# A change to a kernel

A Trainium2 kernel in raw Bass. Each change is traced through the code before it is run; then its result is given, and at the end why.

## The inputs

The reference program's inputs, by name, type and shape:

~~~text
L0_attn_inputs: float32 [32, 256, 128]
L0_attn_Wq: float32 [128, 64]
L0_attn_Wk: float32 [128, 64]
L0_attn_Wg1: float32 [128, 16]
L0_attn_Wg2: float32 [16, 64]
L0_attn_Wv: float32 [128, 128]
L0_attn_Wg: float32 [128, 128]
L0_attn_bg: float32 [128]
L0_attn_Wo: float32 [128, 128]
L0_ffn_gate_w: float32 [8, 128]
L0_ffn_w1: float32 [8, 128, 512]
L0_ffn_w2: float32 [8, 512, 128]
~~~

## The kernel

This version passes the check below. Parts that the changes do not touch are left out, as marked.

~~~python
from contextlib import ExitStack
import concourse.bass as bass
import numpy as np
from concourse import mybir
F32 = mybir.dt.float32
F32R = mybir.dt.float32r
BF16 = mybir.dt.bfloat16
I32 = mybir.dt.int32
U32 = mybir.dt.uint32
ALU = mybir.AluOpType
ACT = mybir.ActivationFunctionType
AX = mybir.AxisListType
P = 128
D = 128
# ... lines 15 to 17 left out
TOKENS = NB * L
E, F = 8, 512
# ... lines 20 to 22 left out
UNIT = 512
TL = UNIT // P
UNITS = TOKENS // UNIT
XB = 4
G = 4
TS = 256
ST = TS // P
TILES = (2 * TOKENS - E) // TS + E
REGION = TOKENS + TS
EARLY = UNITS - 3
FULL = -(-(2 * EARLY * UNIT - E * (TS - 1)) // TS)
RB = 4
DUMP = E * REGION
ROW = D + 3
F_DEST, F_EXPERT, F_DIFF = D, D + 1, D + 2
NOWHERE = 1.0e6
CG = 4
# ... lines 40 to 42 left out
class Step:
    def __init__(self, i, c, m=2):
        self.i, self.c, self.m = i, c, m
    def __add__(self, k):
        return Step(self.i, self.c + k, self.m)
    def __sub__(self, k):
        return Step(self.i, self.c - k, self.m)
    @property
    def n(self):
        return self.i * self.m + self.c
    def of(self, k):
        return self.c % k
    def turns(self, k):
        return self.i * (self.m // k) + self.c // k
    @property
    def par(self):
        return self.of(2)
    @property
    def half(self):
        return self.turns(2)
def wait(eng, sem, value):
    if isinstance(value, int) and value <= 0:
        return
    eng.wait_ge(sem, value)
def steps(eng, first, loop_from, loop_to, last, m, body):
    loop_to -= (loop_to - loop_from) % m
    for s in range(first, loop_from):
        body(Step(s // m, s % m, m), s)
    with eng.Fori(loop_from // m, loop_to // m) as i:
        for c in range(m):
            body(Step(i, c, m), None)
    for s in range(loop_to, last + 1):
        body(Step(s // m, s % m, m), s)
def has(s, k, count):
    return s is None or 0 <= s - k < count
# ... lines 78 to 80 left out
def build(nc, x, projections, setup, others, Wg2, w1, w2, out):
    with ExitStack() as ctx:
        def sb(name, shape, dt=F32):
            return ctx.enter_context(nc.sbuf_tensor(name, shape, dt))
        def sb_twice(name, rounded, shape):
            with nc.sbuf_tensor(name, shape, F32) as first:
                pass
            return first, sb(rounded, shape, F32R)
        def sem(name):
            return ctx.enter_context(nc.semaphore(name))
        rows = nc.dram_tensor("expert_rows", (DUMP + TS, ROW), F32).ap()
        ybuf = nc.dram_tensor("expert_out", (2 * TOKENS, D), F32).ap()
        ps = ctx.enter_context(nc.psum_tensor("ps", [P, 8, 512], F32))
        kbank, dbank, zbank, qbank = (ps[:, b, :] for b in range(4))
        vbank = (kbank, dbank, qbank, kbank)
        tbank, obank = ps[:, 4, :], ps[:, 5, :]
        wrows = [ps[:, 6 + t // 2, t % 2 * DE:(t % 2 + 1) * DE] for t in range(TL)]
        wbank, lbank = [w[:, 0:D] for w in wrows], [w[:, D:DE] for w in wrows]
        pbank, early_bank = obank[:, 0:TL * E], obank[:, 64:64 + E]
# ... lines 100 to 106 left out
        others_c, (cen, tri_f, iota_e, wot, wo, wogw) = columns("others_c", OTHERS)
# ... lines 108 to 111 left out
        iota_e = iota_e.rearrange("p (n e) -> p n e", e=E)
        tri_b = sb("tri_b", [P, 2, P], BF16)
# ... lines 114 to 119 left out
        w1s, w1lo = sb_twice("w1s", "w1lo", [P, E, F])
        w1hi = sb("w1hi", [P, E, F], F32R)
# ... lines 122 to 146 left out
        mask = sb("mask", [P, 2, TL + 1, E], BF16)
# ... lines 148 to 150 left out
        padrow = sb("padrow", [P, ST, ROW])
        iot_i = sb("iot_i", [P, TILES], I32)
        iot = sb("iot", [P, TILES])
        padi = sb("padi", [P, E], I32)
        cnti = sb("cnti", [P, E], I32)
# ... lines 156 to 159 left out
        tge, tgs = sb("tge", [P, FULL, E]), sb("tgs", [P, FULL, E])
        used = sb("used", [P, E])
        texp = sb("texp", [P, TILES])
        trow = sb("trow", [P, TILES])
        row_i = sb("row_i", [P, TILES], I32)
        exp_i = sb("exp_i", [P, TILES], I32)
        xl = sb("xl", [P, RB, ST, ROW])
        xb = sb("xb", [P, 2, 2, TS], F32R)
        wb1 = state_r[:, 1].rearrange("p (u a) f -> p u a f", u=2)
        hb = kv[:].rearrange("p (u a) (f t) -> p u (a f) t", u=2, f=2)
        yo = sb("yo", [P, RB, ST, D])
        fsel = sb("fsel", [P, ST])
        fth = sb("fth", [P, 2, ST])
        fwd = sb("fwd", [P, ST])
        fw = sb("fw", [P, RB, ST])
        fdst = sb("fdst", [P, RB, ST], I32)
        y0 = state[:].rearrange("p u g (t d) -> p (u g) t d", d=D)
        y1 = w1s[:].rearrange("p r (t d) -> p r t d", d=D)
        cs6 = sb("cs6", [P, CG, 6])
        cmv = sb("cmv", [P, 2, CG, 2])
        cln = sb("cln", [P, CG])
# ... lines 181 to 187 stand in the diff
        setup_dve, late_dve = sem("setup_dve"), sem("late_dve")
        pool_passed, dve_passed = sem("pool_passed"), sem("dve_passed")
        wg1t_ps = sem("wg1t_ps")
        wdec_ps = sem("wdec_ps")
        k_ps, d_ps, q_ps, z_ps, v_ps = (sem(s) for s in ("k_ps", "d_ps", "q_ps", "z_ps", "v_ps"))
        k_sb, q_sb = sem("k_sb"), sem("q_sb")
        abs_sb, sexp_sb, sln_sb, lsd_sb, dec_sb, gate_sb = (
            sem(s) for s in ("abs_sb", "sexp_sb", "sln_sb", "lsd_sb", "dec_sb", "gate_sb"))
        kv_sb, scan_sb, qst_sb = sem("kv_sb"), sem("scan_sb"), sem("qst_sb")
        o_ps, osq_sb, hss_sb, hln_sb, hrs_sb, on_sb = (
            sem(s) for s in ("o_ps", "osq_sb", "hss_sb", "hln_sb", "hrs_sb", "on_sb"))
        on_t, go_sb, wo_ps = sem("on_t"), sem("go_sb"), sem("wo_ps")
        lchain, lln_sb, lrs_sb, lsh_sb, y_sb = (
            sem(s) for s in ("lchain", "lln_sb", "lrs_sb", "lsh_sb", "y_sb"))
        w1hi_sb, w1lo_sb = sem("w1hi_sb"), sem("w1lo_sb")
        gw_ps, gw_sb, wogw_ps, diff_sb = (
            sem(s) for s in ("gw_ps", "gw_sb", "wogw_ps", "diff_sb"))
        rchain, mask_sb = sem("rchain"), sem("mask_sb")
        carry_sb, pos_ps, schain, slot_sb, field_sb, ef_sb, dest_sb = (
            sem(s) for s in ("carry_sb", "pos_ps", "schain", "slot_sb", "field_sb", "ef_sb", "dest_sb"))
        scattered = [sem("scattered0"), sem("scattered1")]
        early_sb, cnt_ps, tchain, pad_sb, table_sb, padded = (
            sem(s) for s in ("early_sb", "cnt_ps", "tchain", "pad_sb", "table_sb", "padded"))
        rows_in = [sem(f"rows_in{k}") for k in range(RB)]
        bx_ps, bx_sb, bw_sb = sem("bx_ps"), sem("bx_sb"), sem("bw_sb")
        h_ps, h_sb, yo_ps, yo_sb = (sem(s) for s in ("h_ps", "h_sb", "yo_ps", "yo_sb"))
        fth_sb, fchain, field_read = sem("fth_sb"), sem("fchain"), sem("field_read")
        returned = [sem(f"returned{k}") for k in range(RB)]
        y_in = [sem(f"y_in{k}") for k in range(RC)]
        ya_ps, yr_sb, cchain, cln_sb, crs_sb, csh_sb, co_sb, cl_sb = (
            sem(s) for s in ("ya_ps", "yr_sb", "cchain", "cln_sb", "crs_sb", "csh_sb", "co_sb", "cl_sb"))
        ysum_sb, stored = sem("ysum_sb"), sem("stored")
        CONSTS = [(setup_c[:], setup), (wg2[:], Wg2), (wx[:, WK:WG + 1, :], projections), (others_c[:], others)]
        SET_UP = 6 + G
# ... lines 222 to 227 stand in the diff
        def _(sp):
            def load_x(s, k):
                if not has(k, 0, UNITS):
                    return
                wait(sp, wo_ps, s.n - XB + 1)
                sp.dma_start(xs[:, s.of(XB)], x[bass.ds(s.n, 1)].rearrange("u p n -> (u p) n")).then_inc(x_in[s.of(XB)], 16)
            load_x(Step(0, 0, XB), 0)
            for dst, src in CONSTS:
# ... lines 236 to 242 stand in the diff
            sp.dma_start(rows[DUMP:DUMP + TS, :].rearrange("(p t) d -> p t d", p=P), padrow[:]).then_inc(dump_in, 16)
            steps(sp, XB, XB, UNITS, UNITS - 1, XB, load_x)
            def load_rows(s, k):
                if not has(k, 0, TILES):
                    return
                wait(sp, bx_ps, s.n - RB + 1)
                wait(sp, field_read, s.n - RB + 1)
                at = sp.value_load(row_i[0:1, bass.ds(s.n, 1)], min_val=0, max_val=DUMP)
                sp.dma_start(xl[:, s.of(RB)], rows[bass.ds(at, TS), :].rearrange("(p t) d -> p t d", p=P)
                             ).then_inc(rows_in[s.of(RB)], 16)
# ... lines 253 to 264 stand in the diff
            sp.wait_ge(dump_in, 16)
            sp.wait_ge(table_sb, 4)
            steps(sp, FULL, -(-FULL // RB) * RB, TILES, TILES - 1, RB, load_rows)
            for r, q in enumerate(returned):
                sp.wait_ge(q, len(range(r, TILES, RB)) * ST * 16)
            yv = ybuf.rearrange("(c p t) d -> c p (t d)", c=2, p=P)
            def load_y(s):
                if s < GROUPS:
                    wait(sp, ya_ps if s > RC else yr_sb, max(s - RC, 1) if s >= RC else 0)
                    for c, buf in enumerate((y0, y1)):
                        sp.dma_start(buf[:, s % RC].rearrange("p t d -> p (t d)"),
                                     yv[c, :, s * CG * D:(s + 1) * CG * D]).then_inc(y_in[s % RC], 16)
            def store(s):
                sp.wait_ge(co_sb, (s + 1) * (CG - 1))
                sp.wait_ge(cl_sb, s + 1)
                sp.dma_start(out[:, s * CG:(s + 1) * CG, :], yres[:, s * CG:(s + 1) * CG, 0:D]).then_inc(stored, 16)
# ... lines 281 to 285 left out
            sp.wait_ge(stored, GROUPS * 16)
        @block.gpsimd
        def _(pool):
            nc.gpsimd.memset(padrow[:, :, 0:D], 0.0).then_inc(setup_pool, 1)
# ... lines 290 to 292 left out
            nc.gpsimd.iota(iot_i[:], [[1, TILES]], base=0, channel_multiplier=0).then_inc(setup_pool, 1)
            nc.gpsimd.iota(dest_i[:], [[1, TT]], base=TOKENS // 2, channel_multiplier=TT).then_inc(setup_pool, 1)
            def scatter(s):
                pool.wait_ge(y_sb, (s + 1) * TL)
                pool.wait_ge(field_sb, s + 1)
                pool.wait_ge(ef_sb, s + 1)
                pool.wait_ge(dest_sb, 1)
                pool.wait_ge(slot_sb, s + 1)
                settle(pool)
                for t in range(TL):
                    for c in range(2):
                        m = 2 * t + c
# ... lines 305 to 310 stand in the diff
                if not has(k, 2, TILES):
                    return
                s = s - 2
                pool.wait_ge(yo_sb, (s.n + 1) * ST)
                settle(pool)
                for t in range(ST):
                    pool.indirect_dma_start(
                        out=ybuf, out_offset=bass.IndirectOffsetOnAxis(ap=fdst[:, s.of(RB), t:t + 1], axis=0),
                        in_=yo[:, s.of(RB), t, :], in_offset=None, bounds_check=2 * TOKENS - 1,
                        oob_is_err=False).then_inc(returned[s.of(RB)], 16)
            steps(pool, *SB, give_back)
            for s in range(GROUPS):
                last = yres[:, s * CG + CG - 1, 0:D]
                pool.wait_ge(csh_sb, s + 1)
                nc.gpsimd.tensor_scalar(last, last, crs[:, s % 2, CG - 1:CG], csh[:, s % 2, CG - 1:CG],
                                        ALU.mult, ALU.add).then_inc(cl_sb, 1)
        @block.scalar
        def _(act):
            nc.scalar.preload_act_table_set("natural_log_exp_and_others")
            act.wait_ge(const_in, 16 * len(CONSTS))
            def softplus_in(s, k):
# ... lines 332 to 335 left out
                nc.scalar.activation(soft[:], dbank, ACT.Abs).then_inc(abs_sb, 1)
# ... lines 337 to 343 left out
            def copy_k(s, k):
                if has(k, 0, UNITS):
                    act.wait_ge(k_ps, s.n + 1)
                    wait(act, kv_sb, (s.n - 1) * G)
                    nc.scalar.activation(ks[:, s.par], kbank, ACT.Copy, scale=DK ** -0.5).then_inc(k_sb, 1)
            def decay_exp(s, k):
# ... lines 350 to 352 left out
                wait(act, scan_sb, (s.n - 1) * G)
# ... lines 354 to 356 left out
            def gates(s, k):
                if has(k, 0, UNITS):
# ... lines 359 to 361 left out
                    nc.scalar.activation(gate[:, s.par], zbank, ACT.Silu, bias=bgc).then_inc(gate_sb, 1)
                    nc.scalar.preload_act_table_set("natural_log_exp_and_others")
            def copy_q(s, k):
                if has(k, 0, UNITS):
                    act.wait_ge(q_ps, s.n + 1)
                    wait(act, qst_sb, (s.n - 1) * G)
                    nc.scalar.activation(qs[:, s.par], qbank, ACT.Copy).then_inc(q_sb, 1)
# ... lines 369 to 382 left out
            def layer_root(s, k):
                if has(k, 0, UNITS):
                    act.wait_ge(lchain, (s.n + 1) * 8)
                    wait(act, y_sb, s.n * TL)
                    root(mv[:, :, 1], lln[:], lrs[:], eps[:, 0:1], lln_sb, lrs_sb, s.n)
            def layer_apply(s, k):
                if not has(k, 0, UNITS):
                    return
                act.wait_ge(lsh_sb, s.n + 1)
                for t in range(TL):
                    nc.scalar.activation(yres[:, bass.ds(s.n * TL + t, 1), 0:D].rearrange("p a d -> p (a d)"),
# ... lines 394 to 400 stand in the diff
                    return
                act.wait_ge(rchain, s.n * 9 + 8)
                nc.scalar.activation(yres[:, bass.ds(s.n * TL, TL), F_EXPERT], i8[:, :, 0], ACT.Copy
                                     ).then_inc(ef_sb, 1)
            act.wait_ge(setup_dve, SET_UP)
            for stage in (copy_k, softplus_in, copy_q, softplus):
                stage(Step(0, 0, XB), 0)
            def body(s, k):
                k1, k2, kn = (None,) * 3 if k is None else (k - 1, k - 2, k + 1)
                row_fields(s - 2, k2)
                decay_exp(s, k)
                square(s - 1, k1)
                layer_apply(s - 2, k2)
                head_root(s - 1, k1)
                copy_k(s + 1, kn)
# ... lines 416 to 423 stand in the diff
            last, before = Step(UNITS // XB - 1, XB - 1, XB), Step(UNITS // XB - 1, XB - 2, XB)
            row_fields(before, UNITS - 2)
            layer_apply(before, UNITS - 2)
            square(last, UNITS - 1)
            head_root(last, UNITS - 1)
            layer_root(last, UNITS - 1)
            row_fields(last, UNITS - 1)
            layer_apply(last, UNITS - 1)
            nc.scalar.preload_act_table(ACT.Silu)
            def silu(s, k):
                if not has(k, 0, TILES):
                    return
                for b in range(2):
                    act.wait_ge(h_ps, s.n * 2 + b + 1)
                    if b == 0:
                        wait(act, yo_ps, s.n - 1)
                    nc.scalar.activation(hb[:, s.par, 2 * b:2 * b + 2, :].rearrange("p f t -> p (f t)"),
                                         ps[:, 2 * s.par + b, :], ACT.Silu).then_inc(h_sb, 1)
            def weigh(s, k):
                if not has(k, 0, TILES):
# ... lines 444 to 447 left out
                wait(act, returned[s.of(RB)], s.turns(RB) * (ST * 16))
                for t in range(ST):
                    nc.scalar.activation(yo[:, s.of(RB), t, :], ps[:, 5 + s.par, t * D:(t + 1) * D], ACT.Copy,
                                         scale=fw[:, s.of(RB), t:t + 1]).then_inc(yo_sb, 1)
            def weight_tanh(s, k):
                if has(k, 0, TILES):
                    act.wait_ge(rows_in[s.of(RB)], (s.turns(RB) + 1) * 16)
                    wait(act, fchain, (s.n - 2) * 3 + 2)
                    nc.scalar.activation(fth[:, s.par], xl[:, s.of(RB), :, F_DIFF], ACT.Tanh, scale=0.5
                                         ).then_inc(fth_sb, 1)
            def bodyb(s, k):
# ... lines 459 to 480 left out
        def _(pe):
            pe.wait_ge(const_in, 16 * len(CONSTS))
            def turn(bank, src, tiles, done):
                for t in range(tiles):
                    mm = nc.tensor.transpose(bank[:, t * P:(t + 1) * P], src(t), idn)
                mm.then_inc(done, 1)
            def project(s, bank, w, done):
                nc.tensor.matmul(bank, wx[:, w, :], xs[:, s.of(XB)], start=True, stop=True).then_inc(done, 1)
            def keys(s, k):
                if has(k, 0, UNITS):
                    pe.wait_ge(x_in[s.of(XB)], (s.turns(XB) + 1) * 16)
                    wait(pe, kv_sb, s.n * G)
                    project(s, kbank, WK, k_ps)
            def decays(s, k):
                if has(k, 0, UNITS):
                    wait(pe, kv_sb, (s.n - 1) * G + 2)
                    project(s, dbank, WD, d_ps)
            def queries(s, k):
                if has(k, 0, UNITS):
                    wait(pe, kv_sb, (s.n - 1) * G + 3)
                    project(s, qbank, WQ, q_ps)
            def gate_inputs(s, k):
                if has(k, 0, UNITS):
                    wait(pe, gate_sb, s.n)
                    project(s, zbank, WG, z_ps)
            def values(s, k, g):
                if has(k, 0, UNITS):
                    free = (k_sb, lsd_sb, q_sb, kv_sb)[g]
                    pe.wait_ge(free, s.n * G + 1 if g == 3 else s.n + 1)
                    project(s, vbank[g], WV + g, v_ps)
            def heads(s, k):
                if not has(k, 0, UNITS):
                    return
                pe.wait_ge(qst_sb, (s.n + 1) * G)
# ... lines 515 to 522 left out
            def turn_o(s, k):
                if has(k, 0, UNITS):
                    pe.wait_ge(on_sb, s.n + 1)
                    wait(pe, go_sb, s.n)
                    turn(tbank, lambda t: on[:, s.par, t * P:(t + 1) * P], TL, on_t)
            def residual(s, k):
                if has(k, 0, UNITS):
                    wait(pe, y_sb, s.n * TL)
                    wait(pe, rchain, s.n * 9)
                    for t in range(TL):
                        nc.tensor.matmul(wrows[t], xs[:, s.of(XB), t * P:(t + 1) * P], idn_gw,
                                         start=(t % 2 == 0), stop=False, skip_group_check=True)
            def project_o(s, k):
                if not has(k, 0, UNITS):
                    return
                pe.wait_ge(go_sb, s.n + 1)
                for t in range(TL):
                    mm = nc.tensor.matmul(wrows[t], go[:, t * P:(t + 1) * P], wo_wogw,
                                          start=False, stop=(t % 2 == 1), skip_group_check=True)
                mm.then_inc(wo_ps, 1)
            def positions(s, k, pbank=pbank):
                if not has(k, 0, UNITS):
                    return
                pe.wait_ge(mask_sb, s.n + 1)
                wait(pe, carry_sb, s.n + 1)
                pe.wait_ge(late_dve, 3)
                if k is None or k < UNITS - 2:
                    pe.wait_ge(on_sb, s.n + 2)
                else:
                    pe.wait_ge(kv_sb, UNITS * G)
                    pe.wait_ge(schain, s.n)
                m = mask[:, s.par].rearrange("p t e -> p (t e)")
                nc.tensor.matmul(pbank, tri_b[:, 0, :], m[:, 0:TL * E], start=True, stop=False)
                nc.tensor.matmul(pbank, tri_b[:, 1, :], base_b[:].rearrange("p t e -> p (t e)"),
                                 start=False, stop=False)
                for t in range(1, TL):
                    nc.tensor.matmul(pbank[:, t * E:], tri_b[:, 1, :], m[:, 0:(TL - t) * E],
                                     start=False, stop=False)
                for t in range(TL):
                    mm = nc.tensor.matmul(pbank[:, t * E:(t + 1) * E], tri_b[:, 1, :], m[:, TL * E:],
                                          start=False, stop=(t == TL - 1))
                mm.then_inc(pos_ps, 1)
            nc.tensor.transpose(tbank[0:16, 0:P], wg1, idn).then_inc(wg1t_ps, 1)
            pe.wait_ge(setup_dve, 1)
            nc.tensor.matmul(obank[:, 0:HK], wg1t[:], wg2[:], start=True, stop=True).then_inc(wdec_ps, 1)
            nc.tensor.matmul(ps[:, 6, 0:E], tri_f[:, P:2 * P], gw, start=True, stop=True).then_inc(gw_ps, 1)
            pe.wait_ge(setup_dve, SET_UP)
            for stage in (keys, decays, gate_inputs, queries):
                stage(Step(0, 0, XB), 0)
            values(Step(0, 0, XB), 0, 0)
            pe.wait_ge(gw_sb, 1)
            nc.tensor.matmul(ps[:, 7, 0:E], wot, gw, start=True, stop=True).then_inc(wogw_ps, 1)
            pe.wait_ge(gw_sb, 2)
            def body(s, k):
                k1, k2, kn = (None,) * 3 if k is None else (k - 1, k - 2, k + 1)
# ... lines 578 to 580 left out
                residual(s - 1, k1)
                keys(s + 1, kn)
                if k2 == EARLY:
                    pe.wait_ge(carry_sb, EARLY + 1)
                    pe.wait_ge(on_sb, EARLY + 2)
                    nc.tensor.matmul(early_bank, tri_b[:, 1, :], mask[:, EARLY % 2, TL, :], start=True, stop=True)
                positions(s - 2, k2)
                turn_o(s - 1, k1)
                decays(s + 1, kn)
                values(s + 1, kn, 0)
                queries(s + 1, kn)
                project_o(s - 1, k1)
                gate_inputs(s + 1, kn)
                if k2 == EARLY:
# ... lines 595 to 616 stand in the diff
                pe.wait_ge(bx_sb, (s.n + 1) * 2)
                pe.wait_ge(bw_sb, s.n + 1)
                wait(pe, h_sb, (s.n - 1) * 2)
                for f in range(FT):
                    for m, (a, b) in enumerate(PARTS):
                        mm = nc.tensor.matmul(ps[:, 2 * s.par + f // 2, (f % 2) * TS:(f % 2 + 1) * TS],
                                              wb1[:, s.par, a, f * P:(f + 1) * P], xb[:, s.par, b, :],
                                              start=(m == 0), stop=(m == 2))
                    if f % 2:
                        mm.then_inc(h_ps, 1)
            def outputs(s, k):
                if not has(k, 0, TILES):
                    return
                e = pe.value_load(exp_i[0:1, bass.ds(s.n, 1)], min_val=0, max_val=E - 1)
                pe.wait_ge(h_sb, (s.n + 1) * 2)
                wait(pe, yo_sb, (s.n - 1) * ST)
                for t in range(ST):
                    for f in range(FT):
                        mm = nc.tensor.matmul(
                            ps[:, 5 + s.par, t * P:(t + 1) * P], hb[:, s.par, f, t * P:(t + 1) * P],
# ... lines 637 to 652 stand in the diff
                pe.wait_ge(y_in[s % RC], (s // RC + 1) * 32)
                wait(pe, yr_sb, s - 3)
                nc.tensor.matmul(bank, idn, y0[:, s % RC].rearrange("p t d -> p (t d)"), start=True, stop=False)
                nc.tensor.matmul(bank, idn, y1[:, s % RC].rearrange("p t d -> p (t d)"), start=False, stop=True
                                 ).then_inc(ya_ps, 1)
            for s in range(1, GROUPS):
                add_up(s)
        @block.vector
        def _(dve):
# ... lines 662 to 664 left out
            v.tensor_copy(wg1t[:], tbank[0:16, 0:P]).then_inc(setup_dve, 1)
            for g in range(G):
# ... lines 667 to 670 left out
            for j in range(2):
                v.tensor_copy(wx[:, WD, j * HK:(j + 1) * HK], obank[:, 0:HK]).then_inc(setup_dve, 1)
            v.memset(dec[:].rearrange("p u (b l) -> p u b l", l=L)[:, :, :, 0:1], 0.0).then_inc(setup_dve, 1)
            v.memset(eps[:, 0:1], EPS).then_inc(setup_dve, 1)
            v.memset(eps[:, 1:2], DV * EPS).then_inc(setup_dve, 1)
            def log_sigmoid_d(s, k):
                if has(k, 0, UNITS):
# ... lines 678 to 687 stand in the diff
                        dve.wait_ge(k_sb, s.n + 1)
                    dve.wait_ge(v_ps, s.n * G + g + 1)
                    wait(dve, scan_sb, (s.n - 1) * G + g + 1)
                    v.tensor_tensor(kv[:, g], vbank[g], ks[:, s.par], ALU.mult).then_inc(kv_sb, 1)
            def scan(s, k, g):
                if has(k, 0, UNITS):
                    dve.wait_ge(kv_sb, s.n * G + g + 1)
                    dve.wait_ge(dec_sb, s.n + 1)
                    wait(dve, o_ps, s.n - 1)
                    v.tensor_tensor_scan(state[:, s.par, g], dec[:, s.par], kv[:, g], 0.0,
                                         ALU.mult, ALU.add).then_inc(scan_sb, 1)
            def product(s, k, g):
# ... lines 700 to 703 left out
                dve.wait_ge(scan_sb, s.n * G + g + 1)
                v.tensor_tensor(state[:, s.par, g], qs[:, s.par], state[:, s.par, g], ALU.mult).then_inc(qst_sb, 1)
            def head_sum(s, k):
                if has(k, 0, UNITS):
                    dve.wait_ge(osq_sb, s.n + 1)
                    wait(dve, hln_sb, s.n)
                    v.tensor_reduce(hss[:], osq[:].rearrange("p (h e) -> p h e", e=DV), AX.X, ALU.add
                                    ).then_inc(hss_sb, 1)
            def head_apply(s, k):
                if has(k, 0, UNITS):
                    dve.wait_ge(hrs_sb, s.n + 1)
                    wait(dve, on_t, s.n - 1)
                    v.scalar_tensor_tensor(out=on[:, s.par].rearrange("p (h e) -> p h e", e=DV),
                                           in0=obank.rearrange("p (h e) -> p h e", e=DV), scalar=DV ** 0.5,
                                           in1=hrs[:].unsqueeze(2).to_broadcast([P, TL * H, DV]),
                                           op0=ALU.mult, op1=ALU.mult).then_inc(on_sb, 1)
            def apply_gate(s, k):
                if has(k, 0, UNITS):
                    dve.wait_ge(on_t, s.n + 1)
                    dve.wait_ge(gate_sb, s.n + 1)
                    wait(dve, wo_ps, s.n)
                    v.tensor_tensor(go[:], tbank, gate[:, s.par], ALU.mult).then_inc(go_sb, 1)
# ... lines 726 to 738 left out
            def layer_shift(s, k):
                if has(k, 0, UNITS):
                    dve.wait_ge(lrs_sb, s.n + 1)
                    wait(dve, y_sb, s.n * TL)
                    v.scalar_tensor_tensor(out=lsh[:], in0=mv[:, :, 0], scalar=-1.0, in1=lrs[:],
                                           op0=ALU.mult, op1=ALU.mult).then_inc(lsh_sb, 1)
# ... lines 745 to 752 left out
            def top_experts(s, k):
# ... lines 754 to 760 left out
                v.tensor_tensor(diff[:], m8[:, :, 1], m8[:, :, 0], ALU.subtract).then_inc(diff_sb, 1)
# ... lines 762 to 774 left out
            def masks(s, k):
# ... lines 776 to 778 left out
                v.tensor_tensor(mask[:, s.par, 0:TL], oneh[:, :, 0, :], oneh[:, :, 1, :], ALU.add).then_inc(mask_sb, 1)
            def mask_sums(s, k):
# ... lines 781 to 783 left out
                dve.wait_ge(carry_sb, s.n + 1)
                wait(dve, pos_ps, s.n)
                with nc.allow_low_precision(reason="counts up to TT are exact"):
                    v.tensor_reduce(mask[:, 1 - s.par, TL, :], mask[:, s.par].rearrange("p t e -> p e t"), AX.X,
                                    ALU.add).then_inc(carry_sb, 1)
            def slot_terms(s, k, pbank=pbank):
                if has(k, 0, UNITS):
                    dve.wait_ge(pos_ps, s.n + 1)
                    v.tensor_tensor(sprod[:], oneh[:], pbank.rearrange("p (t e) -> p t e", e=E).unsqueeze(2
                                    ).to_broadcast([P, TL, 2, E]), ALU.mult).then_inc(schain, 1)
            def slots(s, k):
                if not has(k, 0, UNITS):
                    return
                dve.wait_ge(schain, s.n + 1)
                if k is None or k >= 2:
                    dve.wait_ge(scattered[s.par], s.half * (TL * 2 * 16))
                with nc.allow_low_precision(reason="whole numbers"):
                    v.tensor_reduce(slot[:, s.par], sprod[:].rearrange("p t c e -> p (t c) e"), AX.X, ALU.add
                                    ).then_inc(slot_sb, 1)
            dve.wait_ge(gw_ps, 1)
            v.scalar_tensor_tensor(out=gw, in0=ps[:, 6, 0:E], scalar=-1.0 / D, in1=gw, op0=ALU.mult, op1=ALU.add
                                   ).then_inc(gw_sb, 1)
            v.memset(mask[:, 0, TL, :], 0.0).then_inc(carry_sb, 1)
            v.tensor_copy(tri_b[:].rearrange("p a q -> p (a q)"), tri_f).then_inc(late_dve, 1)
            dve.wait_ge(setup_pool, 6)
            v.tensor_copy(iot[:], iot_i[:]).then_inc(late_dve, 1)
            v.tensor_scalar(base_b[:], iota_e[:, 1:2, :].to_broadcast([P, TL, E]), 1.0 / P, None, ALU.mult
# ... lines 811 to 813 left out
            v.tensor_copy(wogw, ps[:, 7, 0:E]).then_inc(gw_sb, 1)
            def body(s, k):
                k1, k2, kn = (None,) * 3 if k is None else (k - 1, k - 2, k + 1)
                log_sigmoid_d(s, k)
                one_hots(s - 2, k2)
                keys_values(s, k, 0)
                layer_shift(s - 2, k2)
                scan(s, k, 0)
                head_sum(s - 1, k1)
                keys_values(s, k, 1)
                masks(s - 2, k2)
                keys_values(s, k, 2)
                keys_values(s, k, 3)
                head_apply(s - 1, k1)
                scan(s, k, 1)
                product(s, k, 0)
                scan(s, k, 2)
                row_diff(s - 2, k2)
                slot_terms(s - 2, k2)
# ... lines 833 to 838 stand in the diff
                product(s, k, 3)
# ... lines 840 to 849 stand in the diff
                ins.then_inc(tchain, 1)
                dve.wait_ge(tchain, n[0])
            def blocks(lift):
                link(v.tensor_scalar(cnts[:], cnti[:], TS.bit_length() - 1, None, ALU.arith_shift_right))
                link(v.tensor_copy(ntf[:], cnts[:]))
                if lift:
                    link(v.tensor_tensor(ntf[:], ntf[:], used[:], ALU.subtract))
                link(v.tensor_tensor_scan(tend[:], iota_e[:, 2, :], ntf[:], 0.0, ALU.mult, ALU.add))
                link(v.scalar_tensor_tensor(out=tstep[:], in0=ntf[:], scalar=-float(TS), in1=iota_e[:, 3, :],
                                            op0=ALU.mult, op1=ALU.add))
            def passed(tiles):
                over_t, over_e = (lambda a: a.unsqueeze(1).to_broadcast([P, tiles, E]),
                                  lambda a: a.unsqueeze(2).to_broadcast([P, tiles, E]))
                link(v.tensor_tensor(tge[:, 0:tiles], over_e(iot[:, 0:tiles]), over_t(tend[:]), ALU.is_ge))
                link(v.tensor_tensor(tgs[:, 0:tiles], tge[:, 0:tiles], over_t(tstep[:]), ALU.mult))
            def places(at, tiles):
                to = slice(at, at + tiles)
                v.tensor_reduce(texp[:, to], tge[:, 0:tiles], AX.X, ALU.add).then_inc(tchain, 1)
                n[0] += 1
                link(v.tensor_reduce(trow[:, to], tgs[:, 0:tiles], AX.X, ALU.add))
                link(v.scalar_tensor_tensor(out=trow[:, to], in0=iot[:, 0:tiles], scalar=float(TS), in1=trow[:, to],
                                            op0=ALU.mult, op1=ALU.add))
            def ranges(at, tiles):
                to = slice(at, at + tiles)
                v.tensor_scalar(row_i[:, to], trow[:, to], float(DUMP), None, ALU.min).then_inc(table_sb, 1)
                v.tensor_scalar(exp_i[:, to], texp[:, to], float(E - 1), None, ALU.min).then_inc(table_sb, 1)
            last, before = Step(UNITS // XB - 1, XB - 1, XB), Step(UNITS // XB - 1, XB - 2, XB)
            one_hots(before, UNITS - 2)
            masks(before, UNITS - 2)
# ... lines 879 to 917 stand in the diff
                    blocks(True)
                    link(v.scalar_tensor_tensor(out=tstep[:, 0:E - 1], in0=used[:, 1:E], scalar=float(TS),
                                                in1=tstep[:, 0:E - 1], op0=ALU.mult, op1=ALU.add))
                    link(v.scalar_tensor_tensor(out=tstep[:, 0:E - 1], in0=used[:, 0:E - 1], scalar=-float(TS),
                                                in1=tstep[:, 0:E - 1], op0=ALU.mult, op1=ALU.add))
                if k == 2:
                    passed(rest)
                if k == 3:
                    places(FULL, rest)
                if k == 4:
                    link(v.tensor_scalar(used[:, 0:1], used[:, 0:1], float(TS), None, ALU.mult))
# ... lines 929 to 952 stand in the diff
                dve.wait_ge(rows_in[s.of(RB)], (s.turns(RB) + 1) * 16)
                wait(dve, field_read, s.n)
                v.tensor_scalar(fsel[:], xl[:, s.of(RB), :, F_EXPERT], texp[:, bass.ds(s.n, 1)], 0.5, ALU.is_equal,
                                ALU.subtract).then_inc(fchain, 1)
                dve.wait_ge(fchain, s.n * 3 + 1)
                dve.wait_ge(fth_sb, s.n + 1)
                v.tensor_tensor(fwd[:], fsel[:], fth[:, s.par], ALU.mult).then_inc(fchain, 1)
                dve.wait_ge(fchain, s.n * 3 + 2)
                wait(dve, yo_sb, (s.n - RB + 1) * ST)
                wait(dve, returned[s.of(RB)], s.turns(RB) * (ST * 16))
                v.tensor_scalar(fw[:, s.of(RB)], fwd[:], -1.0, 0.5, ALU.mult, ALU.add).then_inc(fchain, 1)
# ... lines 964 to 971 stand in the diff
                copy_weights(s + 1, kn)
                fields(s, k)
                late_table(k)
            steps(dve, 0, 8, TILES - 1, TILES + 1, RB, bodyb)
            def final_add(s):
                if s >= GROUPS:
                    return
                group = yres[:, s * CG:(s + 1) * CG, 0:D]
                if s == 0:
                    dve.wait_ge(y_in[0], 32)
                    v.tensor_tensor(y0[:, 0], y0[:, 0], y1[:, 0], ALU.add).then_inc(ysum_sb, 1)
                    dve.wait_ge(ysum_sb, 1)
                    v.tensor_tensor(group, group, y0[:, 0], ALU.add).then_inc(yr_sb, 1)
                else:
                    dve.wait_ge(ya_ps, s)
                    v.tensor_tensor(group, ps[:, s % 4, :].rearrange("p (t d) -> p t d", d=D), group, ALU.add).then_inc(yr_sb, 1)
            def final_stats(s):
# ... lines 989 to 993 left out
                for t in range(CG):
                    v.bn_stats(cs6[:, t, :], yres[:, s * CG + t, 0:D]).then_inc(cchain, 1)
# ... lines 996 to 1054 left out
~~~

## The check

Each version is built for the chip and then run in the instruction-level simulator with its race detector on. The run must end, and the outputs must be finite and agree with the reference within bounds. A version can fail by a data race, a semaphore race, a deadlock, NaN or inf, wrong values, a read of memory that it has not written, or a refusal by the build. The simulator fills memory that was never written with NaN and refuses most reads of bytes that still belong to an earlier tile.

## Change 1, to the kernel above

~~~diff
--- before.py
+++ after.py
@@ -181,7 +181,7 @@
         crs = sb("crs", [P, 2, CG])
         csh = sb("csh", [P, 2, CG])
         const_in = sem("const_in")
-        expert_in = sem("expert_in")
+        w1_in, expert_in = sem("w1_in"), sem("expert_in")
         dump_in = sem("dump_in")
         x_in = [sem(f"x_in{k}") for k in range(XB)]
         setup_pool = sem("setup_pool")
@@ -222,6 +222,8 @@
         SA = (0, XB, UNITS - 2, UNITS - 1, XB)
         SB = (0, 4, TILES - 1, TILES + 1, RB)
         block = ctx.enter_context(nc.Block())
+        def turned_bank(s, k):
+            return ps[:, 3 - k if k in (0, 1) else 4 + 3 * s.par, :]
         def settle(eng):
             eng.sem_inc(pool_passed if eng is nc.gpsimd else dve_passed, 1)
         @block.sync
@@ -236,7 +238,7 @@
                 sp.dma_start(dst, src).then_inc(const_in, 16)
             for k in range(1, XB):
                 load_x(Step(0, k, XB), k)
-            sp.dma_start(w1s[:], w1.rearrange("e d f -> d e f")).then_inc(expert_in, 16)
+            sp.dma_start(w1s[:], w1.rearrange("e d f -> d e f")).then_inc(w1_in, 16)
             for e in range(E):
                 sp.dma_start(w2s[:, e], w2[e].rearrange("(t p) d -> p t d", p=P)).then_inc(expert_in, 16)
             sp.wait_ge(setup_pool, 4)
@@ -253,12 +255,14 @@
             for n, q in enumerate(scattered):
                 sp.wait_ge(q, len(range(n, EARLY, 2)) * TL * 2 * 16)
             sp.wait_ge(table_sb, 2)
-            steps(sp, 0, RB, FULL, FULL - 1, RB, load_rows)
+            for k in range(RB):
+                load_rows(Step(0, k, RB), k)
             sp.wait_ge(pad_sb, 1)
             for e in range(E):
                 at = sp.value_load(padi[0:1, e:e + 1], min_val=0, max_val=DUMP - TS)
                 sp.dma_start(rows[bass.ds(at, TS), :].rearrange("(p t) d -> p t d", p=P),
                              padrow[:]).then_inc(padded, 16)
+            steps(sp, RB, RB, FULL, FULL - 1, RB, load_rows)
             for q in scattered:
                 sp.wait_ge(q, UNITS // 2 * TL * 2 * 16)
             sp.wait_ge(padded, 16 * E)
@@ -305,6 +309,10 @@
                         pool.indirect_dma_start(
                             out=rows, out_offset=bass.IndirectOffsetOnAxis(ap=slot[:, s % 2, m:m + 1], axis=0),
                             in_=yres[:, s * TL + t, :], in_offset=None).then_inc(scattered[s % 2], 16)
+            for e in range(0, E, 2):
+                pool.wait_ge(w1hi_sb, e // 2 + 1)
+                nc.gpsimd.tensor_tensor(w1lo[:, e:e + 2, :], w1s[:, e:e + 2, :], w1hi[:, e:e + 2, :].bitcast(F32),
+                                        ALU.subtract).then_inc(w1lo_sb, 1)
             for s in range(UNITS):
                 scatter(s)
             def give_back(s, k):
@@ -394,7 +402,7 @@
                                          wbank[t], ACT.Identity, bias=lsh[:, t:t + 1], scale=lrs[:, t:t + 1]
                                          ).then_inc(y_sb, 1)
             def split_lead(e):
-                act.wait_ge(expert_in, 16 * (1 + E))
+                act.wait_ge(w1_in, 16)
                 nc.scalar.activation(w1hi[:, e:e + 2, :], w1s[:, e:e + 2, :], ACT.Copy).then_inc(w1hi_sb, 1)
             def row_fields(s, k):
                 if not has(k, 0, UNITS):
@@ -416,8 +424,9 @@
                 gates(s, k)
                 softplus_in(s + 1, kn)
                 copy_q(s + 1, kn)
-                if k is not None and UNITS - E // 2 <= k < UNITS:
-                    split_lead(2 * (k - UNITS + E // 2))
+                if k in (1, 2):
+                    for e in range((k - 1) * E // 2, k * E // 2, 2):
+                        split_lead(e)
                 softplus(s + 1, kn)
                 layer_root(s - 1, k1)
             steps(act, *SA, body)
@@ -595,22 +604,12 @@
                     pe.wait_ge(early_sb, 1)
                 heads(s, k)
             steps(pe, *SA, body)
-            last, before = Step(UNITS // XB - 1, XB - 1, XB), Step(UNITS // XB - 1, XB - 2, XB)
-            positions(before, UNITS - 2, kbank[:, 0:TL * E])
-            residual(last, UNITS - 1)
-            turn_o(last, UNITS - 1)
-            project_o(last, UNITS - 1)
-            positions(last, UNITS - 1, kbank[:, 0:TL * E])
-            pe.wait_ge(carry_sb, UNITS + 1)
-            nc.tensor.matmul(dbank[:, 0:E], tri_b[:, 1, :], mask[:, UNITS % 2, TL, :], start=True, stop=True
-                             ).then_inc(cnt_ps, 1)
-            pe.wait_ge(y_sb, UNITS * TL)
             PARTS = ((0, 0), (1, 0), (0, 1))
             def turn_rows(s, k):
                 if has(k, 0, TILES):
                     pe.wait_ge(rows_in[s.of(RB)], (s.turns(RB) + 1) * 16)
                     wait(pe, bx_sb, (s.n - 1) * 2)
-                    turn(ps[:, 4 + 3 * s.par, :], lambda t: xl[:, s.of(RB), t, 0:D], ST, bx_ps)
+                    turn(turned_bank(s, k), lambda t: xl[:, s.of(RB), t, 0:D], ST, bx_ps)
             def hidden(s, k):
                 if not has(k, 0, TILES):
                     return
@@ -637,16 +636,32 @@
                             w2s[:, bass.ds(e, 1), f, :].rearrange("p a d -> p (a d)"),
                             start=(f == 0), stop=(f == FT - 1))
                 mm.then_inc(yo_ps, 1)
-            pe.wait_ge(table_sb, 2)
+            last, before = Step(UNITS // XB - 1, XB - 1, XB), Step(UNITS // XB - 1, XB - 2, XB)
+            positions(before, UNITS - 2, kbank[:, 0:TL * E])
+            residual(last, UNITS - 1)
+            turn_o(last, UNITS - 1)
+            pe.wait_ge(gate_sb, UNITS)
+            pe.wait_ge(kv_sb, UNITS * G)
             turn_rows(Step(0, 0, RB), 0)
+            project_o(last, UNITS - 1)
+            hidden(Step(0, 0, RB), 0)
+            turn_rows(Step(0, 1, RB), 1)
+            positions(last, UNITS - 1)
+            pe.wait_ge(carry_sb, UNITS + 1)
+            nc.tensor.matmul(tbank[:, 0:E], tri_b[:, 1, :], mask[:, UNITS % 2, TL, :], start=True, stop=True
+                             ).then_inc(cnt_ps, 1)
             def bodyb(s, k):
                 k1, kn = (None,) * 2 if k is None else (k - 1, k + 1)
+                if k == 1:
+                    pe.wait_ge(pad_sb, 1)
+                if k == 2:
+                    pe.wait_ge(y_sb, UNITS * TL)
                 turn_rows(s + 1, kn)
                 hidden(s, k)
                 if k == FULL:
                     pe.wait_ge(table_sb, 4)
                 outputs(s - 1, k1)
-            steps(pe, 0, RB, FULL - 1, FULL + RB - 1 - (FULL - 1) % RB - 1, RB, bodyb)
+            steps(pe, 1, RB, FULL - 1, FULL + RB - 1 - (FULL - 1) % RB - 1, RB, bodyb)
             steps(pe, FULL + RB - 1 - (FULL - 1) % RB, FULL + RB - 1 - (FULL - 1) % RB, TILES - 1, TILES + 1, RB, bodyb)
             def add_up(s):
                 bank = ps[:, s % 4, :]
@@ -678,10 +693,6 @@
                     dve.wait_ge(sln_sb, s.n + 1)
                     v.scalar_tensor_tensor(out=soft[:], in0=dbank, scalar=0.0, in1=soft[:], op0=ALU.min,
                                            op1=ALU.subtract).then_inc(lsd_sb, 1)
-            def split_rest(e):
-                dve.wait_ge(w1hi_sb, e // 2 + 1)
-                v.tensor_tensor(w1lo[:, e:e + 2, :], w1s[:, e:e + 2, :], w1hi[:, e:e + 2, :].bitcast(F32),
-                                ALU.subtract).then_inc(w1lo_sb, 1)
             def keys_values(s, k, g):
                 if has(k, 0, UNITS):
                     if g == 0:
@@ -833,6 +844,7 @@
                 if k2 == EARLY:
                     v.tensor_copy(cnti[:], early_bank).then_inc(early_sb, 1)
                 apply_gate(s - 1, k1)
+                slots(s - 2, k2)
                 scan(s, k, 3)
                 product(s, k, 1)
                 product(s, k, 2)
@@ -840,10 +852,27 @@
                 mask_sums(s - 2, k2)
                 layer_stats(s - 1, k1)
                 top_logits(s - 1, k1)
-                slots(s - 2, k2)
                 layer_aggr(s - 1, k1)
                 top_experts(s - 1, k1)
             steps(dve, *SA, body)
+            def copy_weights(s, k):
+                if not has(k, 0, TILES):
+                    return
+                e = dve.value_load(exp_i[0:1, bass.ds(s.n, 1)], min_val=0, max_val=E - 1)
+                wait(dve, h_ps, (s.n - 1) * 2)
+                v.tensor_copy(wb1[:, s.par, 0, :], w1hi[:, bass.ds(e, 1), :].rearrange("p a f -> p (a f)"))
+                v.tensor_copy(wb1[:, s.par, 1, :], w1lo[:, bass.ds(e, 1), :].rearrange("p a f -> p (a f)")
+                              ).then_inc(bw_sb, 1)
+            def split_rows(s, k):
+                if not has(k, 0, TILES):
+                    return
+                bank = turned_bank(s, k)[:, 0:TS]
+                dve.wait_ge(bx_ps, s.n + 1)
+                wait(dve, h_ps, (s.n - 1) * 2)
+                v.tensor_copy(xb[:, s.par, 0, :], bank).then_inc(bx_sb, 1)
+                dve.wait_ge(bx_sb, s.n * 2 + 1)
+                v.tensor_tensor(xb[:, s.par, 1, :], bank, xb[:, s.par, 0, :].bitcast(F32), ALU.subtract
+                                ).then_inc(bx_sb, 1)
             n = [0]
             def link(ins):
                 n[0] += 1
@@ -879,39 +908,37 @@
             layer_shift(before, UNITS - 2)
             row_diff(before, UNITS - 2)
             mask_sums(before, UNITS - 2)
-            slot_terms(before, UNITS - 2, kbank[:, 0:TL * E])
-            slots(before, UNITS - 2)
             dve.wait_ge(early_sb, 1)
             blocks(False)
             passed(FULL)
             places(0, FULL)
             ranges(0, FULL)
+            slot_terms(before, UNITS - 2, kbank[:, 0:TL * E])
+            slots(before, UNITS - 2)
+            head_sum(last, UNITS - 1)
+            dve.wait_ge(w1lo_sb, E // 2)
+            copy_weights(Step(0, 0, RB), 0)
+            head_apply(last, UNITS - 1)
             link(v.tensor_tensor(used[:], ntf[:], tend[:], ALU.subtract))
             link(v.tensor_scalar(used[:], used[:], float(FULL), 0.0, ALU.add, ALU.max))
             link(v.tensor_tensor(used[:], used[:], ntf[:], ALU.min))
-            head_sum(last, UNITS - 1)
-            split_rest(0)
-            head_apply(last, UNITS - 1)
-            split_rest(2)
             apply_gate(last, UNITS - 1)
-            split_rest(4)
+            split_rows(Step(0, 0, RB), 0)
             layer_stats(last, UNITS - 1)
             top_logits(last, UNITS - 1)
             layer_aggr(last, UNITS - 1)
             top_experts(last, UNITS - 1)
+            layer_shift(last, UNITS - 1)
             one_hots(last, UNITS - 1)
-            layer_shift(last, UNITS - 1)
             masks(last, UNITS - 1)
             row_diff(last, UNITS - 1)
             mask_sums(last, UNITS - 1)
-            slot_terms(last, UNITS - 1, kbank[:, 0:TL * E])
+            slot_terms(last, UNITS - 1)
             slots(last, UNITS - 1)
-            split_rest(6)
             dve.wait_ge(cnt_ps, 1)
-            v.tensor_tensor(padi[:], dbank[:, 0:E], iota_e[:, 1, :], ALU.add).then_inc(pad_sb, 1)
-            link(v.tensor_scalar(cnti[:], dbank[:, 0:E], float(TS - 1), None, ALU.add))
+            link(v.tensor_scalar(cnti[:], tbank[:, 0:E], float(TS - 1), None, ALU.add))
+            v.tensor_tensor(padi[:], tbank[:, 0:E], iota_e[:, 1, :], ALU.add).then_inc(pad_sb, 1)
             dve.wait_ge(table_sb, 2)
-            dve.wait_ge(w1lo_sb, E // 2)
             def late_table(k):
                 rest = TILES - FULL
                 if k == 1:
@@ -929,24 +956,6 @@
                     link(v.tensor_scalar(trow[:, FULL:], trow[:, FULL:], used[:, 0:1], None, ALU.add))
                     ranges(FULL, rest)
                     dve.wait_ge(table_sb, 4)
-            def copy_weights(s, k):
-                if not has(k, 0, TILES):
-                    return
-                e = dve.value_load(exp_i[0:1, bass.ds(s.n, 1)], min_val=0, max_val=E - 1)
-                wait(dve, h_ps, (s.n - 1) * 2)
-                v.tensor_copy(wb1[:, s.par, 0, :], w1hi[:, bass.ds(e, 1), :].rearrange("p a f -> p (a f)"))
-                v.tensor_copy(wb1[:, s.par, 1, :], w1lo[:, bass.ds(e, 1), :].rearrange("p a f -> p (a f)")
-                              ).then_inc(bw_sb, 1)
-            def split_rows(s, k):
-                if not has(k, 0, TILES):
-                    return
-                bank = ps[:, 4 + 3 * s.par, 0:TS]
-                dve.wait_ge(bx_ps, s.n + 1)
-                wait(dve, h_ps, (s.n - 1) * 2)
-                v.tensor_copy(xb[:, s.par, 0, :], bank).then_inc(bx_sb, 1)
-                dve.wait_ge(bx_sb, s.n * 2 + 1)
-                v.tensor_tensor(xb[:, s.par, 1, :], bank, xb[:, s.par, 0, :].bitcast(F32), ALU.subtract
-                                ).then_inc(bx_sb, 1)
             def fields(s, k):
                 if not has(k, 0, TILES):
                     return
@@ -964,8 +973,6 @@
                 v.scalar_tensor_tensor(out=fdst[:, s.of(RB)], in0=fsel[:], scalar=-float(TOKENS),
                                        in1=xl[:, s.of(RB), :, F_DEST], op0=ALU.mult, op1=ALU.add
                                        ).then_inc(field_read, 1)
-            copy_weights(Step(0, 0, RB), 0)
-            split_rows(Step(0, 0, RB), 0)
             def bodyb(s, k):
                 kn = None if k is None else k + 1
                 split_rows(s + 1, kn)
~~~

### Trace

1. The hunks, in order.
- Semaphores: `w1_in` is split off from `expert_in`.
- `turned_bank` is new: bank 3 for tile 0, bank 2 for tile 1, otherwise `4 + 3 * s.par`.
- SP: the `w1s` load now raises `w1_in`. The eight `w2s` loads stay on `expert_in`.
- SP: only four early row loads precede the `pad_sb` wait and the pad writes; the other early loads follow.
- Pool: four subtractions write `w1lo` from `w1s` and `w1hi`, before the scatters.
- Act: `split_lead` waits for `w1_in` at 16, and runs at k=1 and k=2.
- PE: the tail is interleaved with tiles 0 and 1. Counts go to `tbank`, the last positions to `obank`, and `bodyb` starts at 1. The first `table_sb` wait goes.
- DVE: `split_rest` goes, `slots` moves before `scan(s, k, 3)`, `copy_weights` and `split_rows` move up, and the tail is reordered.

2. Trips of the new Act split. `SA` unrolls k=0..3 as XB is 4. At k=1 `range((k - 1) * E // 2, k * E // 2, 2)` is `range(0, 4, 2)`, so e=0, 2. At k=2 it is `range(4, 8, 2)`, so e=4, 6. All four pairs are covered, and `w1hi_sb` reaches 4. The single `w1s` DMA brings `w1_in` to 16, so `act.wait_ge(w1_in, 16)` orders that read.

3. Pool split. `sb_twice` closes `w1s` before it opens `w1lo`, so they appear to share bytes. Does the subtraction destroy an input? Pair e reads and writes the same element positions, and `pool.wait_ge(w1hi_sb, e // 2 + 1)` shows that Act has read that pair. The operands are all SBUF, which Pool may access. DVE later meets `dve.wait_ge(w1lo_sb, E // 2)`, and the four increments make 4. Closed.

4. Could Pool's wait stall the main pipeline? Pool reaches its first scatter only after Act's k=2 trip. DVE `slots` for unit 2 or later needs `scattered`; unit 2 is handled at k=4. Act's k=1 and k=2 do not need a scatter. No cycle. The earlier place of `slots` still follows `slot_terms`, which raises `schain`.

5. Tile 0 and its banks. `turn_rows` for tile 0 writes bank 3, after `pe.wait_ge(gate_sb, UNITS)` has seen Act finish with `zbank`. Tile 1 writes bank 2, and `pe.wait_ge(kv_sb, UNITS * G)` covers the last `vbank[2]` read. `hidden` of tile 0 writes banks 0 and 1. The last reader of bank 0 is `slot_terms(before, ...)`, which stands before `split_rows(Step(0, 0, RB), 0)` on DVE; `pe.wait_ge(bx_sb, (s.n + 1) * 2)` needs 2 from that split. `hidden` of tile 1 writes banks 2 and 3 and needs `bx_sb` at 4, after both splits. Closed.

6. Banks 4 to 7. `positions(last)` waits for `mask_sb` at UNITS, which DVE raises after `head_apply(last)` and `apply_gate(last)`. So `obank` and then `tbank` are free for the positions and the counts. At k=1 `pe.wait_ge(pad_sb, 1)` precedes tile 2's bank 4 and tile 0's output in bank 5. Both count reads and `slot_terms(last)` stand before that increment or are it. At k=2 `pe.wait_ge(y_sb, UNITS * TL)` precedes banks 7 and 6. Closed.

7. Is `exp_i` ready for the early `copy_weights`? The explicit `table_sb` wait now comes later. After `ranges(0, FULL)`, DVE issues `slot_terms` and `slots` waits `dve.wait_ge(schain, s.n + 1)`. The Trainium skill states that the VectorE queue is strict FIFO, and this wait is on a later instruction of that queue. That covers the tables. PE gets its order through `rows_in`, issued after SP's table wait, and through `bw_sb`.

8. `wb1` lies over `state_r[:, 1]`, and the last unit has parity 1. Does the early copy overwrite state that `heads(last)` reads? `head_sum(last)` first waits `dve.wait_ge(osq_sb, s.n + 1)`. The squares take the head products, so PE is done with that state. The `square` body is left out, but its name and its place in the chain support this.

9. Cycle check in the tail. SP loads tiles 0..3 without `pad_sb`; PE needs only tiles 0 and 1 to get to the counts. DVE issues `apply_gate`, then `split_rows(0)`; PE issues `turn_rows(0)`, `project_o`, `hidden(0)`. The gate product does not wait on the split, and the split waits on an already issued turn. DVE's `layer_stats(last)` needs `project_o`, which precedes `hidden`. Then the masks release `positions(last)`, and the counts release `pad_sb`. No cycle.

10. The removed wait. Before, `act.wait_ge(expert_in, 16 * (1 + E))` demanded 144, which is one `w1s` DMA and eight `w2s` DMAs. It ordered the w2 bytes for PE by a chain: Act raised `w1hi_sb`, DVE raised `w1lo_sb`, DVE waited for it before `copy_weights`, and `bw_sb` reached PE. Now Act waits for `w1_in` alone, so the chain carries only `w1s`. Who now waits for the eight loads `sp.dma_start(w2s[:, e], ...).then_inc(expert_in, 16)`?

11. The consumer is `outputs`, which takes `w2s[:, bass.ds(e, 1), f, :]` as the moving operand. Its printed waits are `h_sb` and `yo_sb`, plus the `pad_sb`, `y_sb` and `table_sb` waits in `bodyb`. `h_sb` comes from Act's `silu`, which follows `h_ps`; that follows `bx_sb` and `bw_sb`. `pad_sb` comes from the counts, and `y_sb` from layer outputs. None of them descends from a w2 load. No added line waits for `expert_in`.

12. Could an unchanged left-out line do it? The semaphore formerly totalled 144 and now totals 128. A left-out wait for 144 would now hang. A left-out wait for 128 would, before, have been met by any eight of nine transfers, which the passing version could hardly contain. So a saving hidden wait is improbable.

13. Do later loads on the SP queue imply it? `rows_in` belongs to DMAs issued after the w2 loads. The Trainium skill's DMA page says completion is not FIFO per issuing engine, and that a later DMA's semaphore does not show that an earlier one landed. So `rows_in` reaching 16 gives PE no order with the w2 writes. The long time between them makes landed data likely, so values may well be right, but the race detector needs an edge and finds none.

14. Ranking. Banks, aliases, counts and queue cycles close. The one open access is PE's read of `w2s` in `outputs`, first met for tile 0 at k=1, against the eight SP writes; the missing order holds on every schedule. The forecast is a data race in SBUF on `w2s`. Uninitialised reads or wrong numbers are less likely, since the transfers are issued near the start.

Verdict before the run: it fails with a data race (chance of passing: 14 in 100).

### Result

The version passed the check. It also gave the right result on a Trainium2 chip.

## Why change 1 passed

A near version failed with a data race:

~~~text
PsumBankConflict: PSUM bank conflict (core 0): DVE READ(ps) and the earlier PE WRITE(ps) both use PSUM bank 5, partitions 0-31, and nothing orders them: the earlier instruction is PE instruction #742 and engine DVE is only synchronized with PE instructions through #741.
Prior Instruction I-3293 :  PE Matmult wait:S[carry_sb]>=17 out=[dt.float32@ps_set+2624:[[4096, 128], [1, 8]]] in=[dt.bfloat16@mask_set+32:[[80, 128], [1, 8]], dt.bfloat16@tri_b_set+128:[[256, 128], [1, 128]]] start_tensor_calc=True stop_tensor_calc=True tile_size=(128, 128) tile_position=(0, 0)  update:S[cnt_ps]++1
[cut]
~~~

From that version to this one:

~~~diff
--- before.py
+++ after.py
@@ -649,5 +649,5 @@
             positions(last, UNITS - 1)
             pe.wait_ge(carry_sb, UNITS + 1)
-            nc.tensor.matmul(early_bank, tri_b[:, 1, :], mask[:, UNITS % 2, TL, :], start=True, stop=True
+            nc.tensor.matmul(tbank[:, 0:E], tri_b[:, 1, :], mask[:, UNITS % 2, TL, :], start=True, stop=True
                              ).then_inc(cnt_ps, 1)
             def bodyb(s, k):
@@ -937,6 +937,6 @@
             slots(last, UNITS - 1)
             dve.wait_ge(cnt_ps, 1)
-            link(v.tensor_scalar(cnti[:], early_bank, float(TS - 1), None, ALU.add))
-            v.tensor_tensor(padi[:], early_bank, iota_e[:, 1, :], ALU.add).then_inc(pad_sb, 1)
+            link(v.tensor_scalar(cnti[:], tbank[:, 0:E], float(TS - 1), None, ALU.add))
+            v.tensor_tensor(padi[:], tbank[:, 0:E], iota_e[:, 1, :], ALU.add).then_inc(pad_sb, 1)
             dve.wait_ge(table_sb, 2)
             def late_table(k):
~~~

The near version broke at the reuse of PSUM banks in the tail. PE issues `positions(last, UNITS - 1)` into `pbank`, which is `obank[:, 0:TL * E]` in bank 5, and then the count matmul. DVE's `slot_terms` waits only for `pos_ps`, so nothing orders its read against that later matmul.

The near version put the counts in `early_bank`, `obank[:, 64:64 + E]`. The message's `ps_set+2624` is 5 × 512 + 64, the same bank. PE #742 updates `cnt_ps`; DVE was synchronized only through #741. The DVE read is cut off in the message; the count reads wait for `cnt_ps`, so of the printed DVE reads of bank 5 only the one in `slot_terms` fits. The columns differ, but the message states the rule by bank and partitions, and the PSUM page agrees.

This version writes `tbank[:, 0:E]`, bank 4. Its last DVE reader before the counts, `apply_gate(last, UNITS - 1)`, precedes `mask_sums(last, UNITS - 1)`, whose `carry_sb` increment the matmul awaits. Later, `pe.wait_ge(pad_sb, 1)` holds back tile 2's turn into bank 4 and tile 0's output into bank 5. On DVE, `slot_terms(last, UNITS - 1)` and the `cnti` read come earlier, and the `padi` read is the instruction that raises `pad_sb`.

The trace in hindsight. Step 13 went wrong with "the race detector needs an edge and finds none". It carried the DMA page's chip rule over to the checker, and it stretched that rule. The page's case is a later DMA on fewer engines; each engine's semaphore increment lands only after that engine's earlier writes. Both loads here have 128 partitions outermost, which the page's rule gives 16 engines, so by the page a full `rows_in` does follow the `w2s` bytes. The printed code offered a candidate edge: `load_rows` issues on the same `sp` queue after the `w2s` loads, and `rows_in` reaches PE before `outputs`. Whether the detector counts that edge, or another wait exists, no run shows. The pass shows only that the checker accepted the access. The chip's right result is one run and proves no order.

Step 14's "on every schedule" fell with it. Step 12 only called a hidden wait improbable, too weak for a forecast this firm.

Step 5 swapped two banks: `zbank` is bank 2, and `vbank[2]` is `qbank`, bank 3. Both waits, on `gate_sb` and on `kv_sb`, stand before both turns, so its conclusion holds.

Step 6 closed the real risk correctly, but did not say why counts and positions need separate banks: `slot_terms` waits for `pos_ps`, not for the next matmul.

To carry over. When PE work is interleaved into a tail, check each matmul issued after a result's semaphore increment: if it writes the bank that another engine still reads for that result, disjoint columns do not help. Do not take a chip page's DMA ordering rule as proof of what the race detector reports.
